# A change to a kernel

A Trainium2 kernel in raw Bass. Each change is traced through the code before it is run; then its result is given, and at the end why.

## The inputs

From the reference program:

~~~python
kernel_name = 'mk_gps_d2_gnn_r16_9e2c30'
~~~

The reference program's inputs, by name, type and shape:

~~~text
x: float32 [3125, 256]
src: int32 [100000]
dst: int32 [100000]
L0_gnn_Wq: float32 [2, 256, 256]
L0_gnn_Wk: float32 [2, 256, 256]
L0_gnn_Wv: float32 [2, 256, 256]
L0_gnn_Wo: float32 [2, 256, 256]
L0_gnn_ln_g: float32 [2, 256]
L0_gnn_ln_b: float32 [2, 256]
L0_gnn_w1: float32 [256, 1024]
L0_gnn_b1: float32 [1024]
L0_gnn_w2: float32 [1024, 256]
L0_gnn_b2: float32 [256]
L0_mix_w_qkv: float32 [768, 256, 5]
L0_mix_bn_gamma: float32 [768]
L0_mix_bn_beta: float32 [768]
L0_mix_w_dw: float32 [768, 1, 5]
L0_mix_w_pw: float32 [768, 32, 1]
L0_mix_w_res: float32 [256, 512, 1]
L0_mix_b_res: float32 [256]
L0_ffn_attention_mask: float32 [8, 1, 1, 256]
L0_ffn_wr: float32 [256, 1]
L0_ffn_br: float32 [1]
L0_ffn_w1: float32 [256, 1024]
L0_ffn_b1: float32 [1024]
L0_ffn_w2: float32 [1024, 256]
L0_ffn_b2: float32 [256]
L1_gnn_W: float32 [256, 256]
L1_mix_Wq: float32 [4, 256, 256]
L1_mix_Wk: float32 [4, 256, 256]
L1_mix_Wv: float32 [4, 256, 256]
L1_mix_Wo: float32 [4, 256, 256]
L1_mix_bo: float32 [4, 256]
L1_mix_ln1_g: float32 [4, 256]
L1_mix_ln1_b: float32 [4, 256]
L1_mix_W1: float32 [4, 256, 1024]
L1_mix_b1: float32 [4, 1024]
L1_mix_W2: float32 [4, 1024, 256]
L1_mix_b2: float32 [4, 256]
L1_mix_ln2_g: float32 [4, 256]
L1_mix_ln2_b: float32 [4, 256]
L1_ffn_W_gat: float32 [256, 16]
L1_ffn_att_src: float32 [4, 4]
L1_ffn_att_dst: float32 [4, 4]
L1_ffn_b_gat: float32 [16]
L1_ffn_ln_gamma: float32 [16]
L1_ffn_ln_beta: float32 [16]
L1_ffn_W1: float32 [4, 256, 512]
L1_ffn_b1: float32 [4, 512]
L1_ffn_W2: float32 [4, 512, 256]
L1_ffn_b2: float32 [4, 256]
L1_ffn_edge_index: int32 [2, 65536]
~~~

## The kernel

This version passes the check below. Parts that the changes do not touch are left out, as marked.

~~~python
from contextlib import ExitStack, contextmanager
import math
import numpy as np
import concourse.bass as bass
from concourse import mybir
F32 = mybir.dt.float32
I32 = mybir.dt.int32
BF16 = mybir.dt.bfloat16
ALU = mybir.AluOpType
ACT = mybir.ActivationFunctionType
AX = mybir.AxisListType.X
N, D, E = 3125, 256, 100000
P = 125
NT = N // P
ET = E // P
NV = 832
HEADS, DK = 8, 32
ROW = 2 * D
WIDE = HEADS * (DK + 1) + 1
GG = 4
GROUPS = NV // GG
BIG = 1.0e30
SLOTS = 4
# ... lines 24 to 29 stand in the diff
E2 = 65536
MAXNORM = float(np.float32(1.0) - np.float32(1e-5))
ATANH_MAX = 0.5 * math.log((1.0 + MAXNORM) / (1.0 - MAXNORM))
class Names:
    pass
class Fetch:
    def __init__(self, nc, name):
        self.sem, self.due = nc.alloc_semaphore("fetched_" + name), 0
    def start(self, eng, pairs):
        for dst, dram in pairs:
            eng.dma_start(dst, dram, allow_slow_non_contiguous=True).then_inc(self.sem, 16)
# ... lines 41 to 43 left out
def fetching(*sets):
    def side(block, s):
        @block.sync
        def _(sp):
            for fetch, pairs in sets:
                fetch.start(sp, pairs)
    return side
def together(*sides):
    def side(block, s):
        for one in sides:
            one(block, s)
    return side
# ... lines 56 to 71 left out
def before(eng, sem, t, unit=1, more=0, light=False):
    (eng.wait_ge if light else hold_on(eng))(sem, (t + 1) * unit + more)
def this(eng, sem, t, unit=1, more=0, light=False):
    (eng.wait_ge if light else hold_on(eng))(sem, (t + 2) * unit + more)
def landed(eng, sem, t, unit, light=False):
    (eng.wait_ge if light else hold_on(eng))(sem, (t + 1) * unit)
class Steps:
    def __init__(self, eng, sem, t=None, per=0):
        self.eng, self.sem, self.t, self.per, self.n = eng, sem, t, per, 0
# ... lines 81 to 119 left out
    g.ones = sb("ones", [128, 128])
# ... lines 121 to 126 left out
    g.w1 = sb("w1", [128, 2048])
    g.w2 = sb("w2", [128, 2048])
    g.vec = sb("vec", [128, 64])
    g.brow = sb("brow", [1, 256])
    g.stage = sb("stage", [P, 512])
    g.ht = sb("ht", [128, MIX])
    g.h1 = sb("h1", [128, 2 * MIX])
    g.o = sb("o", [P, MIX])
    g.ps = ctx.enter_context(nc.psum_tensor("ps", [128, 8, 512], F32))
# ... lines 136 to 138 left out
    g.mlp_w, g.proj_w, g.out_w, g.conv_w, g.small_a, g.small_b = (
        Fetch(nc, n) for n in ("mlp", "proj", "out", "conv", "small_a", "small_b"))
# ... lines 141 to 152 left out
        def _(pool):
            nc.gpsimd.iota(it, [[1, 128]], base=0, channel_multiplier=0).then_inc(s["made"], 1)
            nc.gpsimd.iota(lane_i, [[1, 1]], base=0, channel_multiplier=1).then_inc(s["made"], 1)
            nc.gpsimd.memset(g.ident[:, :], 0.0).then_inc(s["made"], 1)
            nc.gpsimd.memset(g.ones[:, :], 1.0).then_inc(s["made"], 1)
            nc.gpsimd.memset(g.unit[:, :], 1.0).then_inc(s["made"], 1)
            nc.gpsimd.memset(g.eps[:, :], 1e-5).then_inc(s["made"], 1)
            pool.wait_ge(s["made"], 6)
            nc.gpsimd.affine_select(out=g.ident[:, :], in_=g.ident[:, :], compare_op=ALU.not_equal, fill=1.0,
                                    base=0, pattern=[[-1, 128]], channel_multiplier=1).then_inc(s["filled"], 1)
# ... lines 163 to 185 left out
    last = v(1000, 8, 100)
# ... lines 187 to 328 left out
                V.tensor_copy(g.relv[:, out], b[:, 256:256 + VP]).then_inc(s["kept"], 1)
# ... lines 330 to 348 left out
            low.totals(nc.tensor, s["summed"])
# ... lines 350 to 360 left out
    for n, row in enumerate((g.pe_steer, g.act_steer)):
# ... lines 362 to 365 left out
def layernorm(nc, g, x, out, gamma=None, beta=None, side=None):
    O3 = None if out is None else out.rearrange("p (t n) -> p t n", t=NT)
    mean, var, rstd, shift = (g.stat[:, k * NT:(k + 1) * NT] for k in range(4))
# ... lines 369 to 372 left out
    half = 15
    with phase(nc, g, "step", "counted", "var_ready", "std_ready", "ready", "scaled", "loaded", "side_a", "side_b") as (block, s):
# ... lines 375 to 378 left out
            def _(sp):
                sp.dma_start(g.o[:, 0:D], gamma.partition_broadcast(P)).then_inc(s["loaded"], 16)
                sp.dma_start(g.o[:, D:2 * D], beta.partition_broadcast(P)).then_inc(s["loaded"], 16)
# ... lines 382 to 397 left out
            V.scalar_tensor_tensor(shift, mean, -1.0, rstd, ALU.mult, ALU.mult).then_inc(s["ready"], 1)
# ... lines 399 to 412 left out
        def _(act):
            act.wait_ge(s["var_ready"], 1)
            nc.scalar.activation(std, var, ACT.Sqrt, bias=g.eps[0:P, :], scale=1.0 / D).then_inc(s["std_ready"], 1)
            act.wait_ge(s["ready"], 1)
            if out is None:
                return
            with act.Fori(0, (NT - half) // 5) as i:
                for n in range(5):
                    t = i * 5 + (half + n)
                    nc.scalar.activation(col(out, t, D), col(x, t, D), ACT.Identity, bias=col(shift, t),
                                         scale=col(rstd, t)).then_inc(s["scaled"], 1)
def laps(eng, n, unrolled):
    if unrolled:
        yield from range(n)
    else:
# ... lines 428 to 434 stand in the diff
    stage_ = [g.stage[:, u * C:(u + 1) * C] for u in range(2)]
    hT_ = [g.ht[:, u * nk * P:(u + 1) * nk * P].rearrange("p (k r) -> p k r", r=P) for u in range(2)]
    psT_ = [g.ps[:, u, 0:nk * P].rearrange("p (k r) -> p k r", r=P) for u in range(2)]
    h1 = g.h1[:, 0:8 * P].rearrange("p (j r) -> p j r", r=P)
    def up(j):
        return g.ps[:, 2 + j // half, (j % half) * P:(j % half + 1) * P]
    unroll = unroll or weave
    def all_here(eng):
        if loads:
            eng.wait_ge(s["loaded"], 16 * len(loads))
        for fetch in ready:
            fetch.wait(eng)
    with phase(nc, g, "loaded", "staged", "turned", "fetched", "up_a", "up_b", "act_a", "act_b", "down",
# ... lines 448 to 451 left out
        def _(sp):
            for dst, dram in loads:
                sp.dma_start(dst, dram, allow_slow_non_contiguous=True).then_inc(s["loaded"], 16)
            if tables:
# ... lines 456 to 459 left out
                def put(t, u):
                    this(sp, s["stored"], t)
                    for dram, rows in tables:
                        sp.dma_start(dram[bass.ds(t * P, P), :], rows[u]).then_inc(written[u], 16)
                with sp.Fori(0, NT // 2) as i:
                    put(i * 2, 0)
                    put(i * 2 + 1, 1)
                put(NT - 1, 0)
                sp.wait_ge(written[0], n * (NT // 2 + 2))
                sp.wait_ge(written[1], n * (NT // 2 + 1))
        @block.scalar
        def _(act):
# ... lines 472 to 480 left out
            def round_(t, u, ahead):
# ... lines 482 to 484 left out
                if hidden:
                    for j in range(nj):
                        if j % half == 0:
# ... lines 488 to 494 stand in the diff
            stage(1, 1)
            if hidden:
                all_here(act)
            for i in laps(act, NT // 2 - 1, unroll):
# ... lines 499 to 504 left out
        def _(pe):
# ... lines 506 to 508 left out
            pe.sem_inc(s["down"], 1)
# ... lines 510 to 514 left out
            def round_(t, u, last):
                hT = hT_[u]
                this(pe, s["fetched"], t)
# ... lines 518 to 524 stand in the diff
                            if weave:
                                weave.sum_pair(t, 1 if j == nj - 1 else 0)
                if not last:
                    turn(t + 1, 1 - u)
                lhs = [h1[:, j, :] for j in range(nj)] if hidden else [hT[:, k, :] for k in range(nk)]
                for wt, ps in outs:
                    for m, left in enumerate(lhs):
                        if hidden and m % half == 0:
# ... lines 533 to 539 stand in the diff
            turn(0, 0)
            all_here(pe)
            for i in laps(pe, NT // 2, unroll):
# ... lines 543 to 577 left out
class Scatter:
    BATCH = 8
    def __init__(self, nc, rows, places, values):
        self.nc, self.rows, self.places, self.values = nc, rows.rearrange("(n o) -> n o", o=1), places, values
# ... lines 582 to 587 left out
    def send(self, pool, first, count):
        B = self.BATCH
# ... lines 590 to 598 left out
    def beside(self, count):
        first = self.take(count)
        def side(block, s):
            @block.gpsimd
            def _(pool):
                self.send(pool, first, count)
        return side
# ... lines 606 to 608 left out
class Ranking:
    def __init__(self, nc, g, at, buckets, windows):
# ... lines 611 to 623 left out
        self.ran, self.marked, self.added = (nc.alloc_semaphore(f"{n}_{buckets}") for n in ("ran", "marked", "added"))
# ... lines 625 to 685 left out
        self.blank = g.view(33000 + 6 * EC, TILES).bitcast(I32)
# ... lines 687 to 690 left out
        for raw, row in ((self.raw_d, 1), (self.raw_s, 0)):
# ... lines 692 to 723 left out
class RankByHigh(Ranking):
    def __init__(self, nc, g, d, scatter):
# ... lines 726 to 728 left out
        self.counts, self.summed, self.steps = (nc.alloc_semaphore(f"high_{n}") for n in ("counts", "summed", "steps"))
        with phase(nc, g, "loaded", "tri", "step") as (block, s):
            @block.sync
            def _(sp):
                scatter.all_landed(sp)
                sp.dma_start(self.packed, d.by_low.rearrange("(p c) -> p c", p=128)).then_inc(s["loaded"], 16)
            @block.gpsimd
            def _(pool):
                self.triangle(pool, s["tri"])
            @block.vector
            def _(dve):
                V = nc.vector
                step = Steps(dve, s["step"])
                dve.wait_ge(s["loaded"], 16)
                step(V.tensor_scalar(high_i, self.packed, 18, None, ALU.logical_shift_right))
                step(V.tensor_copy(self.key, high_i))
# ... lines 745 to 779 left out
def add_into(ps, dst, coef, width=D):
    def finish(V, t, u):
        return V.scalar_tensor_tensor(col(dst, t, width), ps[u], col(coef, t), col(dst, t, width), ALU.mult, ALU.add)
    return finish
def mm_weights(buf, n):
    return lambda k: buf[:, k * n:(k + 1) * n]
# ... lines 786 to 789 left out
def copy_into(ps, dst, rows=None):
    def finish(V, t, u):
        return V.tensor_copy(rows[u] if dst is None else col(dst, t, D), ps[u])
    return finish
def big_weights(g, w1, w2):
    H = w1.shape[1]
    return [(w3(g.w1, 2, H), split_k(w1, 2)), (w3(g.w2, H // 128, D), split_k(w2, H // 128))]
def small_weights(g, b1, b2):
    return [(g.vec[:, 0:b1.shape[0] // 128], b1.rearrange("(j p) -> p j", p=128)), (g.brow[:, :], b2.rearrange("(a n) -> a n", a=1))]
def proj_weights(buf, ws):
    return [(w3(buf[:, 512 * n:512 * (n + 1)], 2, D), split_k(w, 2)) for n, w in enumerate(ws)]
# ... lines 801 to 811 stand in the diff
    step(V.tensor_scalar(out, out, limit, 1.0, ALU.mult, ALU.min))
def mix(nc, g, xn, x, w_qkv, gamma, beta, w_dw, w_pw, w_res, b_res, scatter, next_weights):
# ... lines 814 to 818 left out
    with phase(nc, g, "step", "squared", "summed", "rooted", "ready", "logged") as (block, s):
        scatter.beside(10)(block, s)
        @block.scalar
        def _(act):
            nc.scalar.activation(g.b2, xn, ACT.Square).then_inc(s["squared"], 1)
            act.wait_ge(s["summed"], 1)
            nc.scalar.activation(nq, n2, ACT.Sqrt).then_inc(s["rooted"], 1)
            act.wait_ge(s["ready"], 1)
            nc.scalar.activation(za, n2, ACT.Ln, bias=1.0, scale=1.0)
            nc.scalar.activation(zb, n2, ACT.Ln, bias=1.0, scale=-1.0).then_inc(s["logged"], 1)
# ... lines 829 to 833 left out
            V.tensor_reduce(n2, S3, AX, ALU.add).then_inc(s["summed"], 1)
# ... lines 835 to 837 left out
            V.tensor_scalar(n2, nq, MAXNORM, None, ALU.min).then_inc(s["ready"], 1)
# ... lines 839 to 843 left out
    psA = g.ps[:, 2, 0:4 * P].rearrange("p (j r) -> p j r", r=P)
# ... lines 845 to 850 left out
        def _(act):
            act.sem_inc(s["staged"], 1)
            with act.Fori(0, NT) as t:
                before(act, s["turned"], t)
                nc.scalar.activation(g.stage[:, 0:D], col(xn, t, D), ACT.Copy, scale=col(s1, t)).then_inc(s["staged"], 1)
# ... lines 856 to 876 left out
            dve.sem_inc(s["kept"], 1)
# ... lines 878 to 883 left out
                nc.vector.tensor_copy(H3[:, 4:6, bass.ds(t * P, P)], psB).then_inc(s["kept"], 1)
# ... lines 885 to 891 left out
        def _(sp):
            for a, b in ((gb, gamma), (bb, beta), (dw, w_dw[2])):
                sp.dma_start(a, b.rearrange("(j p) -> p j", p=128), allow_slow_non_contiguous=True).then_inc(s["loaded"], 16)
            sp.dma_start(brw, b_res.partition_broadcast(P)).then_inc(s["loaded"], 16)
            sp.dma_start(w3(g.w2, 4, D), split_k(w_res, 4)).then_inc(s["loaded"], 16)
            sp.wait_ge(s["zeroed"], 1)
            for q in range(4):
                sp.dma_start(BD[32 * q:32 * q + 32, :, 32 * q:32 * q + 32], w_pw[q]).then_inc(s["placed"], 16)
# ... lines 900 to 929 left out
            V.tensor_tensor(sh, bb, sh, ALU.subtract).then_inc(s["ready"], 1)
    FT = g.b2
    psC = [g.ps[0:P, 4 * u:4 * u + 3, :].rearrange("p b n -> p (b n)") for u in range(2)]
    psO = [g.ps[:, 4 * u + 3, 0:4 * P].rearrange("p (k r) -> p k r", r=P) for u in range(2)]
    psF = [g.ps[0:P, 4 * u + 3, 0:D] for u in range(2)]
    with ExitStack() as ctx:
        small = g.cat[0:P, 2 * MIX:2 * MIX + 64]
# ... lines 937 to 1056 left out
                    V.scalar_tensor_tensor(col(FT, t, D), psF[u], nn[u][:, 8:9], brw, ALU.mult, ALU.add).then_inc(s["kept"], 1)
# ... lines 1058 to 1072 left out
        def _(act):
            nc.scalar.activation(sq, FT, ACT.Square).then_inc(s["squared"], 1)
            act.wait_ge(s["summed"], 1)
            nc.scalar.activation(nq, n2, ACT.Sqrt).then_inc(s["rooted"], 1)
            act.wait_ge(s["rooted"], 1)
            nc.scalar.activation(za, nq, ACT.Tanh).then_inc(s["tanhed"], 1)
# ... lines 1079 to 1083 left out
            V.tensor_reduce(n2, sq.rearrange("p (t n) -> p t n", t=NT), AX, ALU.add).then_inc(s["summed"], 1)
# ... lines 1085 to 1094 left out
        def _(dve):
            program(nc.vector, Steps(dve, s["step"]))
def graph_attention_layer(nc, g, d, Wo, gam, bet, upcoming, scatter=None):
    ps = [[g.ps[0:P, 2 + m + 3 * u, 0:D] for u in range(2)] for m in range(3)]
    wts = [g.w1[:, 0:512], g.w1[:, 512:1024], g.w1[:, 1024:1536]]
    rows = [g.h1[0:P, u * ROW:(u + 1) * ROW] for u in range(2)]
# ... lines 1101 to 1103 left out
    def side(block, s):
# ... lines 1105 to 1127 left out
    tile_pass(nc, g, g.h, 2, [(mm_weights(wts[m], D), ps[m]) for m in range(3)], [], split, tables=[(d.kv, rows)], side=side,
              ready=[g.proj_w])
# ... lines 1130 to 1135 left out
        def _(sp):
            g.out_w.start(sp, [(w3(g.h1, 2, D), split_k(Wo, 2))])
            for n, back in enumerate(g.h_back):
                sp.dma_start(g.h[:, n * 5 * D:(n + 1) * 5 * D], d.h_kept[:, n * 5 * D:(n + 1) * 5 * D]).then_inc(back, 16)
            for fetch, pairs in upcoming:
                fetch.start(sp, pairs)
        if first:
            @block.scalar
            def _(act):
                act.wait_ge(s["counted"], 1)
                nc.scalar.activation(g.coef[:, 2 * NT:3 * NT], g.coef[:, NT:2 * NT], ACT.Sqrt).then_inc(s["rooted"], 1)
# ... lines 1147 to 1163 left out
        def _(pool):
            nc.gpsimd.dma_start(g.x, d.x_kept).then_inc(s["side_b"], 16)
            pool.wait_ge(s["side_b"], 16)
    down = [g.ps[0:P, 4 + u, 0:D] for u in range(2)]
    add = add_into(down, g.h, g.unit)
    def finish(V, t, u):
# ... lines 1170 to 1172 left out
    tile_pass(nc, g, g.agg, 2, [(mm_weights(g.h1, D), down)], [], finish, side=None if first else x_back, ready=[g.out_w], unroll=True)
    layernorm(nc, g, g.h, g.h, gam, bet)
def edge_attention(nc, g, d):
    RG, LAG, VB = 10, 6, 16
    NB = NV // VB
    SG = VB // GG
    SCALE = 1.0 / math.sqrt(DK)
    ring = [g.view(k * GG * ROW if k < 6 else 29290 + (k - 6) * GG * ROW, GG * ROW, P).rearrange("p (j c) -> p j c", c=ROW)
            for k in range(RG)]
    ohT = [w[0:P, 1000 * n:1000 * (n + 1)].bitcast(BF16) for w in (g.w1, g.w2) for n in range(2)]
    pr = [g.stage[:, 0:2 * D], g.ht[0:P, 0:2 * D]]
# ... lines 1184 to 1190 stand in the diff
    oh = [g.o[:, 0:GG * P], cat[0:P, 0:GG * P]]
    xT, top, low = (cat[:, 500 + P * n:500 + P * (n + 1)] for n in range(3))
    link = [cat[:, 875 + 126 * n:875 + 126 * (n + 1)] for n in range(2)]
    conn = [cat[0:HEADS, 1127 + 32 * n:1127 + 32 * (n + 1)] for n in range(2)]
# ... lines 1195 to 1202 left out
    zeros = cat[0:P, 1312:1448].bitcast(BF16)
    def heads(m):
# ... lines 1205 to 1212 stand in the diff
    psA = g.ps[0:P, 7, 196:324]
# ... lines 1214 to 1220 stand in the diff
        @block.gpsimd
        def _(pool):
            for k in range(GROUPS):
                if k >= RG:
                    pool.wait_ge(s["weighed"], k - RG + 1)
                for j in range(GG):
                    v = k * GG + j
                    nc.gpsimd.indirect_dma_start(ring[k % RG][:, j, :], None, d.kv,
                                                 bass.IndirectOffsetOnAxis(g.srcv[:, v:v + 1], 0)).then_inc(got[k % RG], 16)
# ... lines 1230 to 1244 left out
        def _(dve):
# ... lines 1246 to 1273 left out
            def hot(k):
                if k >= 2:
                    dve.wait_ge(s["summed"], 1 + GG * (k - 1))
                wide = [P, GG, P]
                V.tensor_tensor(oh[k % 2].rearrange("p (j n) -> p j n", j=GG), g.iota[0:P, 0:P].unsqueeze(1).to_broadcast(wide),
                                g.relv[:, k * GG:(k + 1) * GG].unsqueeze(2).to_broadcast(wide), ALU.is_equal).then_inc(s["hot"], 1)
            def weigh(k):
                b, at = k // SG, (k % SG) * GG * HEADS
# ... lines 1282 to 1288 stand in the diff
            def local_ends(b):
# ... lines 1290 to 1308 left out
            def shift(b):
# ... lines 1310 to 1316 left out
                V.tensor_tensor(low, xT, top, ALU.subtract).then_inc(s["shifted"], 1)
# ... lines 1318 to 1349 left out
        def _(pe):
# ... lines 1351 to 1354 left out
            def pick(k):
# ... lines 1356 to 1360 left out
                for n in range(2):
                    if k:
                        pe.wait_ge(s["multiplied"], 2 * k + n - 1)
                    for j in range(2):
                        e = ((k % SG) * GG + 2 * n + j) * P
                        for m, q in enumerate(g.q_pieces):
                            ins = nc.tensor.matmul(psQ[n][:, j * D:(j + 1) * D], ohT[b % 4][:, e:e + P], q[:, bass.ds(at[2 * n + j], D)],
                                                   start=(m == 0), stop=(m == 2))
                    ins.then_inc(s["picked"], 1)
# ... lines 1370 to 1376 stand in the diff
                nc.tensor.matmul(psC, g.own_head, ends.rearrange("p n j -> p (n j)"), start=True, stop=True).then_inc(s["crossed"], 1)
# ... lines 1378 to 1380 left out
            def turn_back(b):
                pe.wait_ge(s["shifted"], b + 1)
# ... lines 1383 to 1388 stand in the diff
                _, at = nc.values_load_multi_w_load_instructions(
                    g.pe_steer[:, k * 2 * GG:k * 2 * GG + GG], engines=[nc.tensor.engine], min_val=0, max_val=(SLOTS - 1) * 512,
                    skip_runtime_bounds_check_because="a bank number masked to SLOTS, times 512")
                pe.wait_ge(s["weighed"], k + 1)
                pe.wait_ge(s["z_kept"], k + 1)
                pe.wait_ge(s["hot"], k + 1)
                pe.wait_ge(s["rescaled"], b + 1)
                for j in range(GG):
                    if k or j:
                        pe.wait_ge(s["zeroed"], k * GG + j)
                    nc.tensor.matmul(flat[0:P, bass.ds(at[j], WIDE)], oh[k % 2][:, j * P:(j + 1) * P], ms[k % 2][:, j, :], start=False,
                                     stop=True, skip_group_check=True).then_inc(s["summed"], 1)
            for k in range(GROUPS + LAG):
                b, n = k // SG, k % SG
                chained = 1 <= b <= NB
# ... lines 1404 to 1417 left out
        def _(act):
            act.sem_inc(s["evicted"], 2)
            def keep_x(b):
                act.wait_ge(s["turned"], b + 1)
                if b:
                    act.wait_ge(s["shifted"], b)
# ... lines 1424 to 1437 stand in the diff
                    skip_runtime_bounds_check_because="a bank number masked to SLOTS, times 512")
                _, home = nc.values_load_multi_w_load_instructions(
# ... lines 1440 to 1444 left out
                for j in range(GG):
                    v = k * GG + j
                    act.wait_ge(s["evicted"], v + 2)
                    act.wait_ge(s["summed"], v + 1)
                    nc.scalar.copy(flat[0:P, bass.ds(clean[j], WIDE)], zeros[:, 0:WIDE]).then_inc(s["zeroed"], 1)
# ... lines 1450 to 1459 stand in the diff
                chained = 1 <= b <= NB
# ... lines 1461 to 1469 stand in the diff
                    keep_z(k - LAG + 1)
            act.wait_ge(s["evicted"], NV + 2)
            act.wait_ge(s["summed"], NV + 1)
            nc.scalar.copy(g.sums_all[:, NT * WIDE:(NT + 1) * WIDE], g.ps[0:P, (NT - 1) % SLOTS, 0:WIDE]).then_inc(s["last"], 1)
            act.wait_ge(s["last"], 1)
def routed_ffn(nc, g, a, d, scatter):
    xn, x = g.h, g.x
    layernorm(nc, g, x, xn, side=together(scatter.beside(12), fetching(
        (g.mlp_w, big_weights(g, a["L0_ffn_w1"], a["L0_ffn_w2"])), (g.small_b, small_weights(g, a["L0_ffn_b1"], a["L0_ffn_b2"])))))
# ... lines 1479 to 1482 left out
    at = [19200]
# ... lines 1484 to 1496 left out
        def _(pool):
            nc.gpsimd.affine_select(out=tri, in_=g.ones[0:P, 0:P], compare_op=ALU.is_gt, fill=0.0, base=0, pattern=[[1, P]],
                                    channel_multiplier=-1).then_inc(s["tri"], 1)
        scatter.beside(40)(block, s)
        @block.sync
        def _(sp):
            sp.dma_start(wr, a["L0_ffn_wr"].rearrange("n o -> (n o)").partition_broadcast(P)).then_inc(s["loaded"], 16)
            sp.dma_start(br, a["L0_ffn_br"].partition_broadcast(P)).then_inc(s["loaded"], 16)
        @block.tensor
        def _(pe):
            for n in range(8):
                pe.wait_ge(s["counted"], n + 1)
                nc.tensor.matmul(g.ps[0:P, n % 2, 0:16], g.ones[0:P, 0:P], count, start=True, stop=True).then_inc(s["summed"], 1)
            pe.wait_ge(s["marked"], 1)
            pe.wait_ge(s["tri"], 1)
            nc.tensor.matmul(g.ps[0:P, 2, 0:2 * NT], g.ones[0:P, 0:P], marks, start=True, stop=True)
            nc.tensor.matmul(g.ps[0:P, 3, 0:NT], tri, marks[:, NT:2 * NT], start=True, stop=True).then_inc(s["placed"], 1)
# ... lines 1514 to 1562 left out
    mlp(nc, g, xn, 1024, ACT.Gelu_apprx_tanh, x, g.coef[:, 0:NT], ready=[g.mlp_w, g.small_b],
        side=together(scatter.beside(164), fetching((g.conv_w, [(w3(g.cat[:, 0:512], 2, D), split_k(a["L1_gnn_W"], 2))]),
# ... lines 1565 to 1575 left out
    layernorm(nc, g, g.x, g.h, side=together(scatter.beside(12), before_layer(g, a, 0)))
    ps = [g.ps[0:P, 4 + u, 0:D] for u in range(2)]
# ... lines 1578 to 1584 left out
        def _(pool):
            nc.gpsimd.dma_start(d.x_kept, g.x).then_inc(s["side_b"], 16)
            scatter.send(pool, first, 52)
            pool.wait_ge(s["side_b"], 16)
# ... lines 1589 to 1596 left out
    tile_pass(nc, g, g.h, 2, [(mm_weights(g.cat, D), ps)], [], to_table, ready=[g.conv_w],
              tables=[(d.pieces, pieces)], side=side)
    return Convolution(nc, g, d, scatter)
class Convolution:
    RG = 3
    def __init__(self, nc, g, d, scatter):
# ... lines 1603 to 1605 left out
        self.rows = [g.view(32000 + n * W // 2, W // 2, P).bitcast(BF16) for n in range(self.RG * GG)]
        self.oh = [g.cat[0:P, 256 * n:256 * n + 250].bitcast(BF16) for n in range(2)]
        self.bank = [g.ps[0:P, 6 + n, :] for n in range(2)]
        self.got = [nc.alloc_semaphore(f"conv_got{n}") for n in range(self.RG)]
        self.hot, self.summed, self.added, self.back = (nc.alloc_semaphore(f"conv_{n}") for n in ("hot", "summed", "added", "back"))
# ... lines 1611 to 1613 left out
        def _(dve):
            self.nc.vector.memset(self.acc, 0.0)
            self.one_hots(0)
            self.one_hots(1)
# ... lines 1618 to 1622 left out
    def beside(self, pairs, places=0, last=False):
# ... lines 1624 to 1654 left out
            def _(sp):
                self.scatter.all_landed(sp)
            @block.vector
            def _(dve):
                V = nc.vector
                step = Steps(dve, s["step"])
                A3 = self.acc.rearrange("p (t n) -> p t n", t=NT)
                dve.wait_ge(self.added, NV)
                step(V.tensor_tensor(A3, A3, g.dinv[:, :].unsqueeze(2).to_broadcast([P, NT, D]), ALU.mult))
                step(V.tensor_tensor(self.acc, self.acc, y, ALU.add))
                dve.wait_ge(self.back, 16)
                step(V.tensor_tensor(g.x, self.acc, old, ALU.add))
# ... lines 1667 to 1672 left out
        self.home = None
# ... lines 1674 to 1700 left out
        _, home = nc.values_load_multi_w_load_instructions(
            g.act_steer[:, k * 2 * GG + GG + 2 * (q % 2):k * 2 * GG + GG + 2 * (q % 2) + 2], engines=[dve.engine], min_val=0,
            max_val=(NT - 1) * D, skip_runtime_bounds_check_because="a window clamped below NT, times 256")
# ... lines 1704 to 1714 left out
    side = conv.beside(0, places=2)
    layernorm(nc, g, y, None, side=together(side, before_layer(g, a, l)) if l else side)
    ps = [[g.ps[0:P, 2 + 2 * u + m // 2, (m % 2) * D:(m % 2 + 1) * D] for u in range(2)] for m in range(3)]
# ... lines 1718 to 1723 left out
    tile_pass(nc, g, y, 2, [(mm_weights(wts[m], D), ps[m]) for m in range(3)], [], keep, affine=aff,
              scale=g.stat[:, 2 * NT:3 * NT], shift=g.stat[:, 3 * NT:4 * NT], side=conv.beside(NT), weave=conv.woven(1),
              ready=[g.proj_w, g.small_a])
# ... lines 1727 to 1735 left out
        conv.beside(0, places=SOFT)(block, s)
# ... lines 1737 to 1756 left out
        def _(pe):
            pe.wait_ge(s["kcol"], 1)
            for c in range(2):
                ins = nc.tensor.transpose(g.ps[:, 0, c * P:(c + 1) * P], kcol[:, c * 128:(c + 1) * 128], g.ident[0:P, 0:P])
            ins.then_inc(s["kturn"], 1)
            pe.wait_ge(s["kmax"], 1)
            for c in range(2):
                ins = nc.tensor.matmul(g.ps[0:P, 1, c * 128:(c + 1) * 128], g.ones[:, 0:P], bd[:, c, :], start=True, stop=True)
            ins.then_inc(s["krow"], 1)
        @block.scalar
        def _(act):
            act.wait_ge(s["qsub"], 1)
            nc.scalar.activation(q, q, ACT.Exp, scale=S).then_inc(s["qexp"], 1)
            act.wait_ge(s["ksub"], 1)
            nc.scalar.activation(k, k, ACT.Exp, scale=S).then_inc(s["kexp"], 1)
            act.wait_ge(s["kexp"], 1)
# ... lines 1773 to 1777 left out
        conv.beside(0, places=CTX)(block, s)
# ... lines 1779 to 1814 left out
            V.tensor_tensor(ctxT, g.ps[:, 2:4, 0:128], rk, ALU.mult).then_inc(s["ready"], 1)
            dve.wait_ge(s["fused"], 1)
            step(V.tensor_copy(wctx.rearrange("p (c n) -> p c n", c=2), g.ps[:, 0:2, 0:D]))
    down = [g.ps[0:P, 4 + u, 0:D] for u in range(2)]
    tile_pass(nc, g, q, 2, [(mm_weights(wctx, D), down)], [], add_into(down, y, g.unit), bias=True, side=conv.beside(NT),
              weave=conv.woven(1), ready=[g.small_a])
# ... lines 1821 to 1824 left out
        layernorm(nc, g, y, None, side=together(conv.beside(0, places=2), fetching(
            (g.small_b, small_weights(g, a["L1_mix_b1"][l], a["L1_mix_b2"][l]) + per_row(g, a["L1_mix_ln2_g"][l], a["L1_mix_ln2_b"][l])))))
        upcoming = (g.proj_w, mixer_proj(g, a, l + 1)) if l < 3 else (
            g.conv_w, [(w3(g.cat[:, 1400:1432], 2, 16), split_k(a["L1_ffn_W_gat"], 2))])
        side = together(conv.beside(2 * NT + 4, places=INMLP, last=l == 3), fetching(upcoming))
        mlp(nc, g, y, 1024, ACT.Gelu, y, g.unit, ready=[g.mlp_w, g.small_b], affine=(g.vec[:, 32:34], g.vec[:, 34:36]),
            scale=g.stat[:, 2 * NT:3 * NT], shift=g.stat[:, 3 * NT:4 * NT], side=side,
            weave=conv.woven(2, (5, 11, 17, 23)))
# ... lines 1833 to 1870 left out
            def _(pool):
                nc.gpsimd.memset(seq_i[0:HEADS4, 0:1], 0)
                nc.gpsimd.memset(blk[:, 512:640], PAD).then_inc(s["blank"], 1)
# ... lines 1874 to 1942 left out
class Lookup:
    B = 16
    NB = TILES // B
    LAG = 3
    def __init__(self, nc, g, d, edges, ad):
        self.nc, self.g, self.d, self.edges, self.ad = nc, g, d, edges, ad
        self.raw = [g.view(21400 + 1024 * n, 1024).bitcast(BF16) for n in range(2)]
        self.oh = [g.view(23460 + 1024 * n, 1024).bitcast(BF16) for n in range(2)]
        self.bank = [g.ps[:, 6 + n, 0:self.B * HEADS4] for n in range(2)]
# ... lines 1952 to 1982 stand in the diff
            V.wait_ge(self.looked, b - 1)
        V.tensor_scalar(self.oh[b % 2], self.raw[b % 2], self.g.lane[:, :], None, ALU.is_equal).then_inc(self.hot, 1)
    def keep(self, V, b):
        V.wait_ge(self.looked, b + 1)
        V.tensor_copy(self.edges.rows[:, b * self.B:(b + 1) * self.B, 20:24],
                      self.bank[b % 2].rearrange("p (t h) -> p t h", h=HEADS4)).then_inc(self.kept, 1)
# ... lines 1989 to 2000 left out
    def sum_pair(self, t, place):
# ... lines 2002 to 2007 left out
        if first % self.B == 0:
            pe.wait_ge(self.hot, b + 1)
            if b >= 2:
                pe.wait_ge(self.kept, b - 1)
# ... lines 2012 to 2014 left out
        for j in range(2):
            m = (first + j) % self.B
            for n in range(3):
                ins = pe.matmul(self.bank[b % 2][:, m * HEADS4:(m + 1) * HEADS4], self.oh[b % 2][:, m * 128:(m + 1) * 128],
                                self.ad[n][:, bass.ds(at[j], HEADS4)], start=(n == 0), stop=(n == 2))
# ... lines 2020 to 2026 stand in the diff
    CS, LONG = E.CS, E.STEPS_
# ... lines 2028 to 2034 left out
    ends, init, rows = g.ht[:, 0:2], g.ht[:, 4:5], g.h1[0:1, 0:512]
    psR, psC = g.ps[0:1, 6, 0:256], g.ps[:, 7, 0:1]
    with phase(nc, g, "ordered", "turned", "step", "put", "rowed", "carried", "turned_back") as (block, s):
        @block.vector
# ... lines 2039 to 2046 stand in the diff
            dve.wait_ge(s["turned"], 1)
            for n in range(2):
# ... lines 2049 to 2054 left out
                V.tensor_copy(ends[:, 1:2], (own if n else fwd)[:, tail:tail + 1]).then_inc(s["put"], 1)
# ... lines 2056 to 2084 left out
    with phase(nc, g, "turned", "step", "shifted", "expd") as (block, s):
        @block.tensor
        def _(pe):
            for k in range(CS):
                ins = nc.tensor.transpose(flat[:, k * 128:(k + 1) * 128], own[:, k * 128:(k + 1) * 128], g.ident[:, :])
            ins.then_inc(s["turned"], 1)
        @block.vector
        def _(dve):
# ... lines 2093 to 2095 left out
            last = E.ends.rearrange("p (c k) -> p c k", c=CHUNKS)
# ... lines 2097 to 2114 left out
        def _(act):
            act.wait_ge(s["shifted"], 1)
            nc.scalar.activation(E.rows[:, :, 16:20], fwd.rearrange("p (t h) -> p t h", h=HEADS4), ACT.Exp).then_inc(s["expd"], 1)
            act.wait_ge(s["expd"], 1)
def edge_totals(nc, g, d, E, total, x_back, third, back):
# ... lines 2120 to 2131 left out
        def _(act):
            for k in range(NC):
                rows = E.rows[:, k * CH:(k + 1) * CH, :]
                if k >= 2:
                    act.wait_ge(s["summed"], k - 1)
                nc.scalar.copy(pieces[k % 2][:, :, 0, :], rows).then_inc(s["high"], 1)
                act.wait_ge(s["rest"], k + 1)
                nc.scalar.copy(pieces[k % 2][:, :, 1, :], rows).then_inc(s["mid"], 1)
# ... lines 2140 to 2194 left out
    with phase(nc, g, "step", "shifted", "expd") as (block, s):
# ... lines 2196 to 2227 left out
        def _(act):
            act.wait_ge(s["shifted"], 1)
            nc.scalar.activation(both, both, ACT.Exp).then_inc(s["expd"], 1)
# ... lines 2231 to 2240 stand in the diff
    pieces = [g.cat[:, 1144 + 50 * n:1194 + 50 * n].bitcast(BF16) for n in range(3)]
    ps = [g.ps[0:P, 4 + u, 0:16] for u in range(2)]
# ... lines 2243 to 2246 left out
        def _(pool):
            nc.gpsimd.dma_start(d.x_kept, x).then_inc(s["side_b"], 16)
            pool.wait_ge(s["side_b"], 16)
# ... lines 2250 to 2291 left out
            step(V.tensor_tensor(lo, rest, mid, ALU.subtract))
    look = Lookup(nc, g, d, edges, pieces)
# ... lines 2294 to 2301 stand in the diff
    node.table, node.ad = T3, A3
    total, third = g.view(25760, NT * D, P), g.view(32160, NT * D, P)
    back = nc.alloc_semaphore("rows_back")
    sums = edge_totals(nc, g, d, edges, node, total, third, back)
# ... lines 2306 to 2313 left out
    with phase(nc, g, "loaded", "lowset", "step", "var", "std", "shifted", "expd") as (block, s):
        @block.sync
        def _(sp):
            for n, b in enumerate((a["L1_ffn_b_gat"], a["L1_ffn_ln_gamma"], a["L1_ffn_ln_beta"])):
                sp.dma_start(par[:, 16 * n:16 * n + 16], b.partition_broadcast(P)).then_inc(s["loaded"], 16)
        @block.gpsimd
        def _(pool):
            nc.gpsimd.memset(lower, 0.0).then_inc(s["lowset"], 1)
            pool.wait_ge(s["lowset"], 1)
            for n in range(1, EX):
                nc.gpsimd.memset(lower[:, n * EX:n * EX + n], 1.0).then_inc(s["lowset"], 1)
        @block.scalar
        def _(act):
            act.wait_ge(s["var"], 1)
            nc.scalar.activation(q1, v1, ACT.Sqrt, bias=g.eps[0:P, :], scale=1.0 / 16).then_inc(s["std"], 1)
            act.wait_ge(s["shifted"], 1)
            nc.scalar.activation(ex, scr, ACT.Exp).then_inc(s["expd"], 1)
        @block.vector
        def _(dve):
# ... lines 2333 to 2362 left out
            for i in range(EX):
                me = sc3[:, :, i:i + 1].to_broadcast([P, NT, EX])
                gt, eq = c3[:, :, 0:4], c3[:, :, 4:8]
# ... lines 2366 to 2382 left out
        def _(sp):
            for n in range(NT // TS):
                sp.wait_ge(s["mixed"], EX * TS * (n + 1))
                sp.dma_start(out[n * TS * P:(n + 1) * TS * P, :].rearrange("(t p) n -> p t n", p=P),
                             total[:, n * TS * D:(n + 1) * TS * D].rearrange("p (t n) -> p t n", t=TS)).then_inc(s["written"], 16)
            sp.wait_ge(s["written"], 16 * (NT // TS))
# ... lines 2389 to 2467 left out
~~~

## The check

Each version is built for the chip and then run in the instruction-level simulator with its race detector on. The run must end, and the outputs must be finite and agree with the reference within bounds. A version can fail by a data race, a semaphore race, a deadlock, NaN or inf, wrong values, a read of memory that it has not written, or a refusal by the build. The simulator fills memory that was never written with NaN and refuses most reads of bytes that still belong to an earlier tile.

## Change 1, to the kernel above

~~~diff
--- before.py
+++ after.py
@@ -24,6 +24,7 @@
 EC = 65536 // 128
 LOWS, HIGHS, WINDOWS, LAST = 64, 49, 25, 3135
 TILES, CHUNKS, PAD = 544, 32, 4095 << 12
+FILLED = 537
 HEADS4, EX4 = 4, 4
 SOFT, CTX, INMLP = 36, 18, 0
 MIX = 768
@@ -428,7 +429,8 @@
         with eng.Fori(0, n) as i:
             yield i
 def tile_pass(nc, g, src, nk, outs, loads, finish, scale=None, shift=None, affine=None, hidden=None, bias=False, tables=None,
-              row=None, side=None, weave=None, ready=(), unroll=False):
+              row=None, side=None, weave=None, ready=(), unroll=False, home=None):
+    home = home or g
     C = nk * 128
     nj = hidden[0] // 128 if hidden else 0
     half = nj // 2
@@ -488,7 +490,7 @@
                             this(act, s["up_b"] if j else s["up_a"], t)
                             if not j:
                                 before(act, s["down"], t)
-                        ins = nc.scalar.activation(h1[:, j, :], up(j), hidden[1], bias=g.vec[:, j:j + 1])
+                        ins = nc.scalar.activation(h1[:, j, :], up(j), hidden[1], bias=home.vec[:, j:j + 1])
                         if j % half == half - 1:
                             ins.then_inc(s["act_b"] if j == nj - 1 else s["act_a"], 1)
             stage(0, 0)
@@ -518,7 +520,7 @@
                 if hidden:
                     for j in range(nj):
                         for k in range(nk):
-                            ins = nc.tensor.matmul(up(j), g.w1[:, k * hidden[0] + j * 128:k * hidden[0] + (j + 1) * 128],
+                            ins = nc.tensor.matmul(up(j), home.w1[:, k * hidden[0] + j * 128:k * hidden[0] + (j + 1) * 128],
                                                    hT[:, k, :], start=(k == 0), stop=(k == nk - 1))
                         if j % half == half - 1:
                             ins.then_inc(s["up_b"] if j == nj - 1 else s["up_a"], 1)
@@ -533,7 +535,7 @@
                             this(pe, s["act_b"] if m else s["act_a"], t)
                         ins = nc.tensor.matmul(ps[u], left, wt(m), start=(m == 0), stop=(m == len(lhs) - 1 and not bias))
                     if bias:
-                        ins = nc.tensor.matmul(ps[u], g.ones[0:1, 0:P], g.brow[0:1, :], start=False, stop=True)
+                        ins = nc.tensor.matmul(ps[u], g.ones[0:1, 0:P], home.brow[0:1, :], start=False, stop=True)
                 ins.then_inc(s["down"], 1)
                 if weave:
                     weave.sum_pair(t, 2)
@@ -801,11 +803,12 @@
 def per_row(g, gamma, beta):
     return [(g.vec[:, 32 + 2 * n:34 + 2 * n], v.rearrange("(k p) -> p k", p=128)) for n, v in enumerate((gamma, beta))]
 def mlp(nc, g, src, H, func, dst, coef, loads=(), ready=(), affine=None, scale=None, shift=None, side=None, weave=None, tables=None,
-        rows=None):
+        rows=None, home=None):
+    home = home or g
     down = [g.ps[0:P, 4 + u, 0:D] for u in range(2)]
     finish = copy_into(down, dst, rows) if coef is None else add_into(down, dst, coef)
-    tile_pass(nc, g, src, 2, [(mm_weights(g.w2, D), down)], loads, finish, scale=scale, shift=shift, hidden=(H, func), bias=True,
-              affine=affine, tables=tables, side=side, weave=weave, ready=ready)
+    tile_pass(nc, g, src, 2, [(mm_weights(home.w2, D), down)], loads, finish, scale=scale, shift=shift, hidden=(H, func), bias=True,
+              affine=affine, tables=tables, side=side, weave=weave, ready=ready, home=home)
 def norm_factor(V, step, out, sumsq_root, limit):
     step(V.tensor_scalar(sumsq_root, sumsq_root, 1e-15, None, ALU.max))
     step(V.reciprocal(out, sumsq_root))
@@ -1184,7 +1187,8 @@
     ms = [g.view(37610, GG * WIDE, P).rearrange("p (j c) -> p j c", c=WIDE),
           g.h1[0:P, 0:GG * WIDE].rearrange("p (j c) -> p j c", c=WIDE)]
     score = [g.o[:, 500 + 128 * n:628 + 128 * n] for n in range(2)]
-    weight = [g.ht[0:P, 512 + 128 * n:640 + 128 * n] for n in range(2)]
+    weight = g.ps[0:P, 6, 0:128]
+    weight_z = [g.ht[0:P, 512 + 128 * n:640 + 128 * n] for n in range(2)]
     local = g.h1[:, 1060:1060 + 2 * P]
     fwd = g.h1[:, 1310:1310 + P]
     cat = g.cat
@@ -1205,8 +1209,7 @@
         return m[:, :, 0:WIDE - 1].rearrange("p j (h c) -> p j h c", c=DK + 1)
     flat = g.ps.rearrange("p b n -> p (b n)")
     psQ = [g.ps[0:P, 4 + n, :] for n in range(2)]
-    psO = g.ps[0:P, 6, 0:GG * P]
-    psF = g.ps[0:P, 6, 500:508]
+    psF = g.ps[0:P, 7, 500:508]
     psX = g.ps[:, 7, 0:P]
     psC = g.ps[0:HEADS, 7, 128:160]
     psS = g.ps[:, 7, 160:196]
@@ -1214,7 +1217,7 @@
     eq = [f"got{c}" for c in range(RG)] + [f"rel{c}" for c in range(4)] + [f"linked{c}" for c in range(2)]
     with phase(nc, g, "set", "chain", "one_hot", "picked", "multiplied", "reduced", "turned", "x_kept", "ended", "crossed",
                "carried", "selected", "shifted", "turned_back", "weights", "factors", "rescaled", "weighed", "f_made", "hot", "z_kept", "zeroed",
-               "summed", "evicted", "last", *eq) as (block, s):
+               "summed", "evicted", "last", "weights_z", *eq) as (block, s):
         got = [s[f"got{c}"] for c in range(RG)]
         rel = [s[f"rel{c}"] for c in range(4)]
         linked = [s[f"linked{c}"] for c in range(2)]
@@ -1282,7 +1285,7 @@
                 dve.wait_ge(s["weights"], b + 1)
                 if k >= 2:
                     dve.wait_ge(s["summed"], 1 + GG * (k - 1))
-                a = weight[b % 2][:, at:at + GG * HEADS].rearrange("p (j h) -> p j h", j=GG)
+                a = weight[:, at:at + GG * HEADS].rearrange("p (j h) -> p j h", j=GG)
                 V.tensor_tensor(heads(ms[k % 2])[:, :, :, 0:DK],
                                 ring[k % RG][:, :, D:ROW].rearrange("p j (h c) -> p j h c", c=DK),
                                 a.unsqueeze(3).to_broadcast([P, GG, HEADS, DK]), ALU.mult).then_inc(s["weighed"], 1)
@@ -1370,7 +1373,7 @@
             def turn(b):
                 pe.wait_ge(s["reduced"], 2 * SG * (b + 1))
                 if b:
-                    pe.wait_ge(s["weights"], b)
+                    pe.wait_ge(s["factors"], b)
                 nc.tensor.transpose(psX, score[b % 2], g.ident[0:P, 0:P]).then_inc(s["turned"], 1)
             def cross(b):
                 pe.wait_ge(s["ended"], b + 1)
@@ -1383,6 +1386,7 @@
                 nc.tensor.transpose(psA, low, g.ident[:, :]).then_inc(s["turned_back"], 1)
             def factor_row(b):
                 pe.wait_ge(s["carried"], b + 1)
+                pe.wait_ge(s["shifted"], b + 1)
                 nc.tensor.matmul(psF, g.ones[0:HEADS, 0:P], drops, start=True, stop=True).then_inc(s["f_made"], 1)
             def add_up(k):
                 b = k // SG
@@ -1424,14 +1428,18 @@
                 nc.scalar.copy(xT, psX).then_inc(s["x_kept"], 1)
             def factors(b):
                 act.wait_ge(s["f_made"], b + 1)
+                act.wait_ge(s["turned_back"], b + 1)
                 if b:
                     act.wait_ge(s["rescaled"], b)
                 nc.scalar.activation(factor, psF, ACT.Exp, scale=first_row).then_inc(s["factors"], 1)
             def weights(b):
                 act.wait_ge(s["turned_back"], b + 1)
+                if b:
+                    act.wait_ge(s["weighed"], SG * b)
+                nc.scalar.activation(weight, psA, ACT.Exp, scale=SCALE).then_inc(s["weights"], 1)
                 if b >= 2:
-                    act.wait_ge(s["weighed"], SG * (b - 1))
-                nc.scalar.activation(weight[b % 2], psA, ACT.Exp, scale=SCALE).then_inc(s["weights"], 1)
+                    act.wait_ge(s["z_kept"], SG * (b - 1))
+                nc.scalar.activation(weight_z[b % 2], psA, ACT.Exp, scale=SCALE).then_inc(s["weights_z"], 1)
             def evict(k):
                 _, bank = nc.values_load_multi_w_load_instructions(
                     g.act_steer[:, k * 2 * GG:k * 2 * GG + GG], engines=[nc.scalar.engine], min_val=0, max_val=(SLOTS - 1) * 512,
@@ -1450,10 +1458,10 @@
                     nc.scalar.copy(g.sums_all[:, bass.ds(home[j], WIDE)], flat[0:P, bass.ds(bank[j], WIDE)]).then_inc(s["evicted"], 1)
             def keep_z(k):
                 b, at = k // SG, (k % SG) * GG * HEADS
-                act.wait_ge(s["weights"], b + 1)
+                act.wait_ge(s["weights_z"], b + 1)
                 if k >= 2:
                     act.wait_ge(s["summed"], 1 + GG * (k - 1))
-                a = weight[b % 2][:, at:at + GG * HEADS].rearrange("p (j h) -> p j h", j=GG)
+                a = weight_z[b % 2][:, at:at + GG * HEADS].rearrange("p (j h) -> p j h", j=GG)
                 nc.scalar.copy(heads(ms[k % 2])[:, :, :, DK], a).then_inc(s["z_kept"], 1)
             for k in range(GROUPS + LAG):
                 b, n = k // SG, k % SG
@@ -1461,9 +1469,8 @@
                 if n == 0 and chained:
                     keep_x(b - 1)
                 if n == 1 and chained:
+                    weights(b - 1)
                     factors(b - 1)
-                if n == 1 and chained:
-                    weights(b - 1)
                 if k >= LAG:
                     evict(k - LAG)
                 if LAG - 1 <= k < GROUPS + LAG - 1:
@@ -1952,31 +1959,39 @@
         self.sent, self.fed = 0, 0
         self.got = [nc.alloc_semaphore(f"rows_got{n}") for n in range(EX4)]
         self.came = [nc.alloc_semaphore(f"rel_came{n}") for n in range(2)]
-        self.hot, self.looked, self.kept = (nc.alloc_semaphore(f"look_{n}") for n in ("hot", "looked", "kept"))
+        self.hot, self.looked, self.kept, self.blank = (nc.alloc_semaphore(f"look_{n}") for n in ("hot", "looked", "kept", "blank"))
         self.share = TILES // EX4
         self.place = {"PE": 0, "DVE": 0}
-    def feed(self, pool):
+    def feed(self, sp):
         b = self.fed
         self.fed += 1
         if b >= 2:
-            pool.wait_ge(self.hot, b - 1)
+            sp.wait_ge(self.hot, b - 1)
         n = self.B * 128
-        self.nc.gpsimd.dma_start(self.raw[b % 2], self.d.rel2[b * n:(b + 1) * n].partition_broadcast(128)).then_inc(self.came[b % 2], 16)
+        sp.dma_start(self.raw[b % 2], self.d.rel2[b * n:(b + 1) * n].partition_broadcast(128)).then_inc(self.came[b % 2], 16)
+    def rows_of(self, e):
+        return range(e * self.share, min(FILLED, (e + 1) * self.share))
     def beside(self, e):
         last = 3 * NT * (e + 1)
         feeds = min(self.NB, (last - 1 - self.LAG) // 8 + 2)
         def side(block, s):
             @block.gpsimd
             def _(pool):
-                todo = feeds - self.fed
-                for n in range(self.share):
-                    if n % 9 == 0 and n // 9 < todo:
-                        self.feed(pool)
-                    t = e * self.share + n
+                if e == 0:
+                    nc = self.nc
+                    nc.gpsimd.memset(self.edges.rows[:, FILLED:TILES, 0:20], 0.0).then_inc(self.blank, 1)
+                for t in self.rows_of(e):
                     self.nc.gpsimd.indirect_dma_start(self.edges.rows[:, t, 0:20], None, self.d.tab,
                                                       bass.IndirectOffsetOnAxis(self.edges.src[:, t:t + 1], 0)).then_inc(self.got[e], 16)
-                assert self.fed == feeds
+            @block.sync
+            def _(sp):
+                while self.fed < feeds:
+                    self.feed(sp)
         return side
+    def rows_here(self, eng):
+        eng.wait_ge(self.blank, 1)
+        for e, q in enumerate(self.got):
+            eng.wait_ge(q, 16 * len(self.rows_of(e)))
     def compare(self, V, b):
         V.wait_ge(self.came[b % 2], 16 * (b // 2 + 1))
         if b >= 2:
@@ -2020,7 +2035,7 @@
         if first % self.B == self.B - 2:
             ins.then_inc(self.looked, 1)
     def close(self):
-        self.nc.clear_and_free_semaphores(self.got + self.came + [self.hot, self.looked, self.kept])
+        self.nc.clear_and_free_semaphores(self.got + self.came + [self.hot, self.looked, self.kept, self.blank])
         self.nc.all_engine_barrier()
 def edge_weights(nc, g, look):
     E = look.edges
@@ -2039,8 +2054,7 @@
         def _(dve):
             V = nc.vector
             step = Steps(dve, s["step"])
-            for q in look.got:
-                dve.wait_ge(q, 16 * look.share)
+            look.rows_here(dve)
             for k in range(CS):
                 ins = V.tensor_copy(steps4(own)[:, k], R4[:, :, k, 16:20])
             ins.then_inc(s["ordered"], 1)
@@ -2231,10 +2245,19 @@
             act.wait_ge(s["expd"], 1)
     return mine
 def experts(nc, g, a, d, out):
+    H, EX = HEADS4, EX4
     edges = SortedEdges(nc, g, d)
     xn, x = g.h, g.x
-    layernorm(nc, g, x, xn)
-    H, EX = HEADS4, EX4
+    brief = [Names() for _ in range(2)]
+    for u, one in enumerate(brief):
+        one.w1, one.w2, one.vec = g.w1[:, 1024 * u:1024 * (u + 1)], g.w2[:, 1024 * u:1024 * (u + 1)], g.vec[:, 8 * u:8 * (u + 1)]
+        one.brow, one.here = (g.o[0:1, 512:768], g.proj_w) if u else (g.brow[:, :], g.mlp_w)
+    def weights_of(e):
+        one = brief[e % 2]
+        small = [(one.vec[:, 0:4], a["L1_ffn_b1"][e].rearrange("(j p) -> p j", p=128)),
+                 (one.brow, a["L1_ffn_b2"][e].rearrange("(a n) -> a n", a=1))]
+        return fetching((one.here, big_weights(one, a["L1_ffn_W1"][e], a["L1_ffn_W2"][e]) + small))
+    layernorm(nc, g, x, xn, side=weights_of(0))
     hg = g.view(12800, NT * 16, P)
     tab, ad = g.cat[0:P, 0:500], g.cat[0:P, 500:600]
     gate = g.cat[0:P, 1294:1394]
@@ -2294,8 +2317,9 @@
     half = [g.o[:, u * D:(u + 1) * D] for u in range(2)]
     homes = [g.x, g.b2, None, xn]
     for e in range(EX):
-        mlp(nc, g, xn, 512, ACT.Gelu, homes[e], None, big_weights(g, a["L1_ffn_W1"][e], a["L1_ffn_W2"][e])
-            + small_weights(g, a["L1_ffn_b1"][e], a["L1_ffn_b2"][e]), side=look.beside(e), weave=look, tables=None if homes[e] is not None else [(d.y_kept, half)], rows=half)
+        beside = together(weights_of(e + 1), look.beside(e)) if e + 1 < EX else look.beside(e)
+        mlp(nc, g, xn, 512, ACT.Gelu, homes[e], None, ready=[brief[e % 2].here], side=beside, weave=look,
+            tables=None if homes[e] is not None else [(d.y_kept, half)], rows=half, home=brief[e % 2])
     edge_weights(nc, g, look)
     look.close()
     node = Names()
~~~

### Trace

1. The hunks, in order.
 - `FILLED = 537` beside `TILES = 544`.
 - `tile_pass` and `mlp` gain `home`, which supplies `vec`, `w1`, `w2`, `brow`.
 - Edge attention: `weight` becomes one PSUM tile, bank 6 columns 0:128. `weight_z` keeps the two SBUF slots in `g.ht` 512:768.
 - `psO` is dropped. `psF` moves from bank 6 to bank 7 columns 500:508.
 - New semaphore `weights_z`. Waits change in `turn`, `factor_row`, `factors`, `weights`, `keep_z`. `weights` is now called before `factors`.
 - `Lookup`: `feed` moves from gpsimd to sync, row gathers stop at tile 537, a memset fills 537:544, and `blank` and `rows_here` are new.
 - `experts`: weights are double buffered in halves of `g.w1`, `g.w2`, `g.vec`, and in `brow` or `g.o[0:1, 512:768]`. They are fetched on `mlp_w` and `proj_w` one expert ahead.

2. Does the weight size fit? For H=512, W1 as `w3(one.w1, 2, 512)` takes 1024 columns and W2 as `w3(one.w2, 4, 256)` takes 1024. The halves 0:1024 and 1024:2048 fit exactly. The bias takes 4 columns of an 8-column slot. In `tile_pass`, `home.w1[:, k*512 + j*128 ...]` reaches 1024 and `home.vec[:, j:j+1]` has j<4. `one.brow` for u=1 is `[1, 256]`, on partition 0 like `g.ones[0:1, 0:P]`. `g.o` is `[P, 768]`, so 512:768 is in bounds, and `half` uses only 0:512.

3. Does the layernorm before the experts touch those buffers? `layernorm(nc, g, x, xn, side=weights_of(0))` has no gamma, so the load into `g.o` is absent. Expert 0 goes to `g.w1`, `g.w2` 0:1024, `g.vec` 0:8 and `g.brow`. Does anything between there and expert 0 use those? The `hg` projection takes weights from `g.cat` (1400:1432) through `conv_w`. `SortedEdges` precedes the fetch. Lines 2250 to 2291 between are left out, so their use of `g.w1` cannot be seen.

4. Overwrite while in use: expert e's phase fetches e+1 into the other half, last read in phase e-1. The passing code already reloads `g.w1` inside the next `tile_pass` phase, so the phase end separates them. For e=0 the other half is `g.w1` 1024:2048, whose previous readers are earlier phases.

5. Semaphore accounting: `Fetch.start` issues its increments, and `fetch.wait` compares with `due`, which is bumped in left-out lines 41 to 43. `fetching((one.here, pairs))` passes one set of four pairs, the same form as in `routed_ffn`. `mlp_w` receives experts 0 and 2; expert 2 is started in phase 1, after expert 0's full count was waited for. `proj_w` receives 1 and 3 likewise. The start for e+1 is on another semaphore than the one waited on in phase e, so the counts do not mix. `together(weights_of(e + 1), look.beside(e))` opens two `@block.sync` bodies, as `tile_pass` already does beside `fetching`.

6. Sync order in an expert phase: the fetches, then feeds, plus the `tables` body for e=2. With `side` before the tables loop, feeds block the stores; with it after, the stores block the feeds. Feed b waits `hot >= b-1`. For e=2, `last = 225` and `feeds = min(34, 221//8+2 = 29)`. For e=1, `last = 150` and `feeds = 146//8+2 = 20`. So e=2 feeds batches 20 to 28, and the last waits `hot >= 27`, late in the phase.

7. Can that close a cycle? If feeds come first, the stores of tile t wait behind feed 28. `finish` for e=2 writes `rows[u]`, which is `half[u]`. DVE must wait for `written[u]` before reusing a slot, so from about tile 2 it would wait for a store behind the feeds. The feeds wait `hot`, incremented by DVE in `compare`, interleaved with the tiles. That is a cycle: DVE at tile 2 waits for the store of tile 0, and sync sits at feed 22 or so waiting for `hot` from DVE's later compares. If stores come first, sync's first loop waits `stored` for all 25 tiles; DVE compares need `came` for batch 20 and later, and feeds for them would sit behind all stores. At phase start of e=2 twenty batches (0 to 19) have been fed.

8. Progress of the lookup when e=2 starts: in passing code the expression allows feeds through `(last-1-LAG)//8 + 2`, one batch per 8 steps of 2 tiles each (B=16). Each tile has three `sum_pair` calls. By the end of e=1, 150 calls less LAG give pair 146, inside batch 18; batch 19 is fed and may have been compared. In e=2, pair 152 starts batch 19 and pair 160 starts batch 20. Pair 160 comes at call about 163, tile (163-150)/3 = 4. So batch 20's compare falls at or before tile 4 of 25. With stores first, DVE waits for `came` of batch 20, sync is in the stores loop waiting `stored` for a later tile, and DVE stops there. That order is a cycle as well.

9. Which waits are certain? `put` has `this(sp, s["stored"], t)`, so a store needs DVE's increment for its tile. With the feeds first, feed 20 needs `hot >= 19`, feed 21 needs `hot >= 20`, feed 22 needs `hot >= 21`, meaning batch 20 compared. DVE's guard on the row slots is in left-out lines, but only two slots exist and `written[u]` must gate them in a kernel that passes a race detector. Feed 28 needs batch 26 compared, pair 200, around tile 17. DVE cannot reach tile 17 without the store of tile 0. Both orders close a cycle. In the old code the feeds ran on gpsimd, beside sync's stores, so no such coupling existed.

10. Is the tables path really taken? `homes = [g.x, g.b2, None, xn]`, so e=2 passes `tables=[(d.y_kept, half)]`, and `rows=half`. `tile_pass` issues it under `@block.sync` at `if tables:`. Two sync bodies of one block run on one in-order stream, which is how `loads`, the fetches and stores share it. The fetch bodies never wait, so earlier combinations were harmless.

11. Edge attention, `weight` in bank 6: `weights(b)` waits `weighed >= 8... `; correcting by numbers, SG = 16//4 = 4, so `weighed >= 4b` covers all groups of batch b-1. ScalarE writes 128 fp32 columns and VectorE reads them with a PSUM input and an SBUF `ring` input, which is legal. `weigh` waits `weights >= b+1`. Bank 6 has only these two users, and both orders are semaphored.

12. Bank 7: `psF` follows `turned_back` through `shifted` on PE; `factors` waits both `f_made` and `turned_back`. `turn(b)` waits `factors >= b`, after `weights` on ScalarE's FIFO. The next batch's writes therefore follow both reads. DVE reads `psX`-side tiles in this bank in left-out lines, but `factor_row` waits `shifted`, set after DVE's `low`. In `weight_z`, reuse waits `z_kept >= 4(b-1)`. No collision shows.

13. Rows: EX4 shares of 136 give ranges 0:136, 136:272, 272:408, 408:537, so the last `got` is 16*129. Tiles 537:544 get zeros from the memset with `blank`. `edge_weights` waits both. The memset zeros 0:20, and `Lookup.keep` writes 20:24, so no overlap. Whether 537 covers all real windows rests on left-out code: 100000/128 is 781.25, which exceeds 544, so tiles count something else (100000 edges over 544*128 = 69632 slots, E2 = 65536 real). 65536/128 = 512 plus 25 windows of padding makes 537, consistent.

14. Weighing. The attention and row changes close on printed waits. Expert 2 puts waiting feeds and waiting stores on the one sync stream, and each order blocks on DVE work that needs the other. It happens on every schedule unless the left-out body interleaves them, which the printed `put` loop does not. The forecast is a hang in the third expert pass.

Verdict before the run: it deadlocks (chance of passing: 14 in 100).

### Result

The version deadlocked.

~~~text
DeadlockException: Deadlock detected!
simulate(): machine quiescent with 23 timeline(s) still parked — deadlock:
  Core 0: DVE waits for SP, SP waits for DVE.
  The program has branches, so an instruction said to be still to come may never run.
  Core 0: DVE is stuck at I-168840 (TensorCopy, kernel.py:794): written_a_61 (Sem136) is 0 and must be >= 16. SP I-164536 (EventSemaphore, just after kernel.py:1971) would add 16, but comes 8 instructions after I-164521, where SP is stuck; 2 more instructions would add to it.
  Core 0: SP is stuck at I-164521 (DMACopy, kernel.py:1971): look_hot (Sem116) is 20 and must be >= 21. DVE I-168850 (TensorScalarPtr, kernel.py:1999) would add 1, but comes 6 instructions after I-168840, where DVE is stuck; 13 more instructions would add to it.
  Core 0: ACT is stuck at I-164604 (EventSemaphore, just b
~~~

## Trying a fix

Steps 6, 7 and 9 found this fault. The message shows their feeds-first order: SP at feed 22 needs `look_hot` 21 but it is 20; DVE's copy for tile 2 needs `written_a_61` at 16. Expert 2's feeds need the pool queue again; the rest stay on sync.

~~~diff
--- before.py
+++ after.py
@@ -1952,4 +1952,5 @@
     NB = TILES // B
     LAG = 3
+    STORED = 2
     def __init__(self, nc, g, d, edges, ad):
         self.nc, self.g, self.d, self.edges, self.ad = nc, g, d, edges, ad
@@ -1959,20 +1960,26 @@
         self.sent, self.fed = 0, 0
         self.got = [nc.alloc_semaphore(f"rows_got{n}") for n in range(EX4)]
-        self.came = [nc.alloc_semaphore(f"rel_came{n}") for n in range(2)]
+        self.came = [nc.alloc_semaphore(f"rel_came{n}") for n in range(4)]
         self.hot, self.looked, self.kept, self.blank = (nc.alloc_semaphore(f"look_{n}") for n in ("hot", "looked", "kept", "blank"))
         self.share = TILES // EX4
         self.place = {"PE": 0, "DVE": 0}
-    def feed(self, sp):
+    def feeds_to(self, e):
+        return min(self.NB, (3 * NT * (e + 1) - 1 - self.LAG) // 8 + 2)
+    def aside(self, b):
+        return self.feeds_to(self.STORED - 1) <= b < self.feeds_to(self.STORED)
+    def arrival(self, b):
+        kin = [c for c in range(b % 2, b + 1, 2) if self.aside(c) == self.aside(b)]
+        return self.came[b % 2 + (2 if self.aside(b) else 0)], 16 * len(kin)
+    def feed(self, eng):
         b = self.fed
         self.fed += 1
         if b >= 2:
-            sp.wait_ge(self.hot, b - 1)
+            eng.wait_ge(self.hot, b - 1)
         n = self.B * 128
-        sp.dma_start(self.raw[b % 2], self.d.rel2[b * n:(b + 1) * n].partition_broadcast(128)).then_inc(self.came[b % 2], 16)
+        eng.dma_start(self.raw[b % 2], self.d.rel2[b * n:(b + 1) * n].partition_broadcast(128)).then_inc(self.arrival(b)[0], 16)
     def rows_of(self, e):
         return range(e * self.share, min(FILLED, (e + 1) * self.share))
     def beside(self, e):
-        last = 3 * NT * (e + 1)
-        feeds = min(self.NB, (last - 1 - self.LAG) // 8 + 2)
+        feeds = self.feeds_to(e)
         def side(block, s):
             @block.gpsimd
@@ -1981,11 +1988,14 @@
                     nc = self.nc
                     nc.gpsimd.memset(self.edges.rows[:, FILLED:TILES, 0:20], 0.0).then_inc(self.blank, 1)
-                for t in self.rows_of(e):
+                for n, t in enumerate(self.rows_of(e)):
+                    if e == self.STORED and n % 9 == 0 and self.fed < feeds:
+                        self.feed(pool)
                     self.nc.gpsimd.indirect_dma_start(self.edges.rows[:, t, 0:20], None, self.d.tab,
                                                       bass.IndirectOffsetOnAxis(self.edges.src[:, t:t + 1], 0)).then_inc(self.got[e], 16)
-            @block.sync
-            def _(sp):
-                while self.fed < feeds:
-                    self.feed(sp)
+            if e != self.STORED:
+                @block.sync
+                def _(sp):
+                    while self.fed < feeds:
+                        self.feed(sp)
         return side
     def rows_here(self, eng):
@@ -1994,5 +2004,5 @@
             eng.wait_ge(q, 16 * len(self.rows_of(e)))
     def compare(self, V, b):
-        V.wait_ge(self.came[b % 2], 16 * (b // 2 + 1))
+        V.wait_ge(*self.arrival(b))
         if b >= 2:
             V.wait_ge(self.looked, b - 1)
~~~

Expert 2's sync stream then holds only unwaited fetches and stores, and the pool's nine feeds, 20 to 28, wait on DVE alone, among 136 gathers that wait for nothing printed. Pool arrivals get two semaphores of their own, so the counts per queue must match `arrival`; `close` frees all four. The main risk is a later fault that the hang hid, such as `FILLED` cutting real rows or the blank rows' values. Chance of passing: 77 in 100.

The patched version passed the check.

The run confirms the cure: the cycle is gone, and `FILLED` and the blank rows hold in the simulator; a chip run was not made. Expert 2's feeds give up sync. Of the DMAs on expert 2's sync stream the fetches alone are unwaited: each store waits for `stored`. The try's "DVE's copy for tile 2" guesses at left-out lines: the missing add is an SP EventSemaphore, likely a priming one, so tile 0 is likelier. "need the pool queue" is too strong: feeds placed between stores could also serve.

## Why change 1 failed

The rule is that an engine's stream is in order: whatever SP holds behind a waiting feed cannot run until DVE satisfies that feed, so DVE must need none of it before it has done so. Before the change, `feed` sat on gpsimd, apart from SP's stores.

What DVE lacked is likely a priming increment in left-out lines: the final wait for slot 0 is `n * (NT // 2 + 2)`, 14 units for 13 stores.

A chip would hang too (not run): a DMA's semaphore wait happens on the issuing sequencer, by the Trainium skill's DMA page.

The trace in hindsight. The forecast was right. Steps 7 and 9 decided it.

Step 7 is false in "from about tile 2 it would wait for a store behind the feeds": the add that DVE lacked is an SP EventSemaphore rather than a store, so DVE likely stops at tile 0. Step 7's "DVE at tile 2 waits for the store of tile 0" falls with it.

Step 9 inferred the `written` gate from left-out lines; the message confirms it. Steps 7 and 8 left open which SP body comes first; the result settles that the feeds do. Step 3 (lines between) and step 13 (why 537) rested on left-out lines; the patched version keeps both and passes, which shows no fault from either on this run's inputs in the simulator.

Step 1 is false in "halves of `g.w1`, `g.w2`, `g.vec`" as to `g.vec`: its two slots are columns 0:8 and 8:16 of 64. This too has no part in the deadlock.

Step 12 is false in "`psF` follows `turned_back` through `shifted` on PE": `factor_row` and `turn_back` both wait for `shifted`, so that wait does not put one after the other. This has no part in the deadlock.

To carry over. When waiting DMA issues move onto a queue that carries other work, list everything issued behind each wait, priming increments included, and check whether the engine that must satisfy that wait needs any of it first, directly or through another engine.
